# A change to a kernel

A Trainium2 kernel in raw Bass. Each change is traced through the code before it is run; then its result is given, and at the end why.

## The inputs

The reference program's inputs, by name, type and shape:

~~~text
L0_attn_x: float32 [4, 1024, 128]
L0_attn_qkv_w: float32 [128, 384]
L0_attn_qkv_b: float32 [384]
L0_attn_out_w: float32 [128, 128]
L0_attn_out_b: float32 [128]
L0_ffn_router_w: float32 [8, 128]
L0_ffn_rg: float32 [8, 128, 512]
L0_ffn_ru: float32 [8, 128, 512]
L0_ffn_rd: float32 [8, 512, 128]
L0_ffn_sg: float32 [128, 1024]
L0_ffn_su: float32 [128, 1024]
L0_ffn_sd: float32 [1024, 128]
L1_attn_ln_gamma: float32 [128]
L1_attn_ln_beta: float32 [128]
L1_attn_Wq: float32 [128, 128]
L1_attn_bq: float32 [128]
L1_attn_Wk: float32 [128, 128]
L1_attn_bk: float32 [128]
L1_attn_Wv: float32 [128, 128]
L1_attn_bv: float32 [128]
L1_attn_Wo: float32 [128, 128]
L1_attn_bo: float32 [128]
L1_attn_mu: float32 [1, 1, 1, 1]
L1_ffn_wqkv: float32 [2, 128, 1536]
L1_ffn_q_scale: float32 [2, 64]
L1_ffn_k_scale: float32 [2, 64]
L1_ffn_wo: float32 [2, 512, 128]
L1_ffn_ln_g: float32 [2, 128]
L1_ffn_ln_b: float32 [2, 128]
L1_ffn_w1: float32 [2, 128, 682]
L1_ffn_b1: float32 [2, 682]
L1_ffn_w2: float32 [2, 341, 128]
L1_ffn_b2: float32 [2, 128]
L2_attn_g: float32 [1]
L2_attn_uv_w: float32 [640, 128]
L2_attn_gamma: float32 [2, 128]
L2_attn_beta: float32 [2, 128]
L2_attn_w_rel: float32 [255]
L2_attn_o_w: float32 [128, 256]
L2_attn_res_scale: float32 [128]
L2_ffn_router_w: float32 [8, 128]
L2_ffn_wg: float32 [8, 128, 512]
L2_ffn_wu: float32 [8, 128, 512]
L2_ffn_wd: float32 [8, 512, 128]
L3_attn_Wq: float32 [128, 128]
L3_attn_Wk: float32 [128, 128]
L3_attn_Wv: float32 [128, 128]
L3_attn_Wb: float32 [16, 128]
L3_attn_Wo: float32 [128, 128]
L3_attn_conv_q: float32 [128, 4]
L3_attn_conv_k: float32 [128, 4]
L3_attn_conv_v: float32 [128, 4]
L3_attn_o_norm_w: float32 [8]
L3_ffn_W1: float32 [128, 512]
L3_ffn_b1: float32 [512]
L3_ffn_quantum_phases: float32 [512]
L3_ffn_quantum_weights_real: float32 [512]
L3_ffn_quantum_weights_imag: float32 [512]
L3_ffn_W2: float32 [512, 128]
L3_ffn_b2: float32 [128]
~~~

## The kernel

This version passes the check below. Parts that the changes do not touch are left out, as marked.

~~~python
from contextlib import ExitStack
import numpy as np
import concourse.bass as bass
from concourse import mybir
F32 = mybir.dt.float32
BF16 = mybir.dt.bfloat16
I32 = mybir.dt.int32
ALU = mybir.AluOpType
ACT = mybir.ActivationFunctionType
AX = mybir.AxisListType.X
NT = 4096
NC = 32
NB = 4
T = 1024
# ... lines 15 to 18 left out
class Signal:
    def __init__(self, sem):
        self.sem, self.n, self.at = sem, 0, {}
    def up(self, key=None, by=1):
        self.n += by
        self.at[key] = self.n
        return self.sem, by
class Rehearsal:
    def then_inc(self, sem, by):
        return self
# ... lines 29 to 36 left out
    def wait_ge(self, signal, key=LAST):
        if key is LAST:
            count = signal.n
        else:
            count = signal.at[key] if self.real else signal.at.get(key, 0)
        if self.met.get(signal, 0) < count:
            self.met[signal] = count
            if self.real:
                self.op.wait_ge(signal.sem, count)
class Banks:
    def __init__(self):
        self.of, self.until = {}, {}
    def take(self, e, bank, key, *until):
        for signal, event in self.until.get(bank, ()):
            e.wait_ge(signal, event)
        self.until[bank] = until
        self.of[key] = bank
        return bank
class Ring:
    def __init__(self, *banks):
        self.b, self.i = banks, 0
    def next(self):
        b = self.b[self.i % len(self.b)]
        self.i += 1
        return b
# ... lines 62 to 108 left out
def program(nc, a, out):
    ctx = ExitStack()
    with ctx:
        core = Core(nc, ctx)
        sb, dram, stage, sig = core.sb, core.dram, core.stage, core.sig
        PS = ctx.enter_context(nc.psum_tensor("PS", [128, 8, 512], F32))
        PM, PV, SC = sig("pe_products"), sig("pe_weighted"), sig("pe_scores")
        AC, PW = sig("act_done"), sig("act_weights")
        DV, DG = sig("dve_done"), sig("dve_gated")
# ... lines 118 to 122 left out
        XT = sb([128, NT])
# ... lines 124 to 128 left out
        def take(e, bank, key, *until):
            return core.banks.take(e, bank, key, *until)
# ... lines 131 to 163 left out
        def turn_pe(e, src, tag, ring, wait, evac, n=NC):
# ... lines 165 to 216 left out
        def attention(first, wq, wk, wv, bq, bk, bvb, wo, extra, load, row, mix=None, also=None):
            with ExitStack() as c:
# ... lines 219 to 262 left out
                def order():
# ... lines 264 to 352 left out
                def const_rows(e):
                    e.wait_ge(DV, "ones")
                    for u in range(2):
                        for lo in (KP, 64 + KP):
                            for x, (dst, src, n) in enumerate(
                                    ((Kx, consts[0], 2),) if first else
                                    ((Kx, consts[0], 1), (Kx, consts[1], 1), (Kx, consts[2], 1), (Qx, consts[3], 3))):
                                at = lo + x % 3
# ... lines 361 to 370 left out
                def pe(e):
# ... lines 372 to 391 left out
                    for what, *i in order():
# ... lines 393 to 398 left out
                        elif what == "v":
                            b, kq = i
                            bm = take(e, ring.next(), (what, *i), (DV, (what, *i)))
                            for k in range(4):
                                x0 = b * T + (4 * kq + k) * 128
# ... lines 404 to 411 left out
                        elif what == "send":
# ... lines 413 to 415 left out
                            e.op.transpose(PS[0:32, bm, 0:128], MP[:].rearrange("p s a q -> p (s a q)"),
                                           ident[:]).then_inc(*PM.up(("send", p)))
# ... lines 418 to 429 left out
                        elif what == "tile":
                            p, ps, blk, ti = i
                            u0, nu = TILES[ti]
                            bk = 3 * (n % 2)
# ... lines 434 to 488 left out
                def act(e):
# ... lines 490 to 495 left out
                    for what, *i in order():
# ... lines 497 to 520 left out
                        elif what == "tile":
                            p, ps, blk, ti = i
                            u0, nu = TILES[ti]
                            bk = 3 * (n % 2)
# ... lines 525 to 548 left out
                def dve(e):
                    def then():
                        e.wait_ge(DV)
                        return e.op
# ... lines 553 to 573 left out
                    for what, *i in order():
# ... lines 575 to 633 left out
                        elif what == "parts":
# ... lines 635 to 637 left out
                            if p:
                                e.wait_ge(PM, ("send", p - 1))
# ... lines 640 to 643 left out
                        elif what == "send":
                            p, = i
                            e.wait_ge(PM, ("send", p))
# ... lines 647 to 696 left out
                    def then():
                        e.wait_ge(PO)
                        return e.op
# ... lines 700 to 810 left out
        class Mixture:
            def __init__(self, c, c1, pre, names, router, second, slots):
# ... lines 813 to 815 left out
                self.picks = [(sb([128, NC], I32, c), sb([128, NC], I32, c), sb([128, NC], c=c)) for _ in range(2)]
# ... lines 817 to 858 left out
            def route_pe(self, e):
                e.wait_ge(RT, "route")
                for k in range(NC):
                    t = e.op.matmul(PS[:, 3, 8 * k:8 * k + 8], XT[:, 128 * k:128 * k + 128], self.rw[:], start=True,
# ... lines 863 to 903 left out
            def route_dve(self, e):
# ... lines 905 to 909 left out
                def then():
                    e.wait_ge(DV)
                    return e.op
# ... lines 913 to 1028 left out
                for k, K in enumerate((K1, K2)):
                    yield
                    dst, src, w = self.picks[k]
# ... lines 1032 to 1035 left out
                    then().tensor_scalar(p1[:], self.tok[:], float(NT * k), None, ALU.add).then_inc(*DV.up())
                    then().tensor_scalar(p2[:], m[:], 0.0, None, ALU.is_ge).then_inc(*DV.up())
                    then().tensor_tensor(p1[:], p1[:], p2[:], ALU.mult).then_inc(*DV.up())
                    then().tensor_scalar(m[:], m[:], float(SLOTS), None, ALU.add).then_inc(*DV.up())
                    then().tensor_copy(src[:], m[:]).then_inc(*DV.up())
                    then().tensor_tensor(m[:], m[:], p1[:], ALU.add).then_inc(*DV.up())
                    then().tensor_copy(dst[:], m[:]).then_inc(*DV.up("picks"))
            def send(self, e):
                e.wait_ge(GZ, "zeros")
                for ch in range(NC):
                    for dst, src, w in self.picks:
                        e.op.indirect_dma_start(
                            GX, bass.IndirectOffsetOnAxis(ap=dst[:, ch:ch + 1], axis=0), XN[:, ch, :],
                            None).then_inc(*SENT.up("rows", 16))
            def gather(self, e, RB, ch, S=DV):
                if ch >= NR:
                    e.wait_ge(S, ("row", ch - NR))
                for k, (dst, src, w) in enumerate(self.picks):
                    e.op.indirect_dma_start(
                        RB[:, ch % NR, k, :], None, GY,
                        bass.IndirectOffsetOnAxis(ap=src[:, ch:ch + 1], axis=0)).then_inc(*GR[ch % NR].up(ch, 16))
            def combine_pool(self, e, RB, ch):
                y = RB[:, ch % NR]
                e.wait_ge(GR[ch % NR], ch)
                for k, (dst, src, w) in enumerate(self.picks):
# ... lines 1061 to 1064 left out
            def combine(self, e, RB, ch):
                e.wait_ge(GR[ch % NR], ch)
                for k, (dst, src, w) in enumerate(self.picks):
# ... lines 1068 to 1071 left out
            def experts(self, also_pool=None, also_sp=None):
                ws, WE, slots, YE = self.ws, self.WE, self.slots, self.YE
                with ExitStack() as c:
# ... lines 1075 to 1078 left out
                    def order():
                        for x in range(3):
                            yield "fetch", x
                        yield "flip", 0
                        for x in range(8):
                            if x < 7:
                                yield "flip", x + 1
                            yield "up", x
                            if x:
                                yield "down", x - 1
                            if x + 3 < 8:
                                yield "fetch", x + 3
                        yield "down", 7
                    def sp(e):
# ... lines 1093 to 1095 left out
                        for what, x in order():
# ... lines 1097 to 1102 left out
                            elif what == "down":
                                e.wait_ge(AC, ("down", x))
# ... lines 1105 to 1107 left out
                                if x + slots < 8:
                                    e.wait_ge(PM, ("down", x))
                                    self.weights(e, x + slots)
                    def pe(e):
                        pairs = Ring(0, 2)
                        for what, x in order():
# ... lines 1114 to 1120 left out
                            elif what == "up":
                                e.wait_ge(DV, ("flip", x))
                                e.wait_ge(WE[x % slots], x)
                                for f in range(4):
                                    for i in range(2):
                                        b = take(e, pairs.next(), ("gu"[i], x, f), (DV if i else AC, (x, f)))
# ... lines 1127 to 1132 left out
                            elif what == "down":
                                take(e, 6, ("down", x), (AC, ("down", x)))
# ... lines 1135 to 1140 left out
                                t.then_inc(*PM.up(("down", x)))
                    def act(e):
                        for what, x in order():
                            if what == "up":
                                for f in range(4):
# ... lines 1146 to 1149 left out
                                    e.op.activation(SG[n % 3][:], PS[:, b:b + 2, 0:320], ACT.Silu).then_inc(
                                        *AC.up((x, f)))
                            elif what == "down":
                                e.wait_ge(PM, ("down", x))
                                if x > 1:
                                    e.wait_ge(GYS[x % 2], x - 2)
                                e.op.copy(YE[x % 2][:], PS[:, 6:8, :].rearrange("p a n -> p (a n)")[:, 0:640]
                                          ).then_inc(*AC.up(("down", x)))
                    def dve(e):
                        for what, x in order():
# ... lines 1160 to 1165 left out
                            elif what == "up":
                                for f in range(4):
# ... lines 1168 to 1170 left out
                                    if x > 1:
                                        e.wait_ge(PM, ("down", x - 2))
# ... lines 1173 to 1176 left out
        def shared_expert(mix, sg, su, sd, load):
            nf = 8
            with ExitStack() as c:
                H = [sb([128, nf, 512], c=c) for _ in range(2)]
                SG = [sb([128, 512], c=c) for _ in range(4)]
                mix.route_tiles(c)
                def order():
                    yield "route", 0, 0
                    for j in range(8):
                        for f in range(nf):
                            yield "up", j, f
                            i = nf * j + f
                            if i % 2 and i < 24:
                                yield ("sums" if i in (7, 11) else "route"), j, f
                        if j:
                            yield "down", j - 1, 0
                    yield "down", 7, 0
                def pe(e):
                    ring, ring2 = Ring(0, 1, 2, 4, 5), Ring(6, 7)
                    steps = mix.route_pe(e)
                    next(steps)
                    e.wait_ge(SH)
                    for what, j, f in order():
                        if what == "up":
                            xs = XT[:, 512 * j:512 * j + 512]
                            fs = slice(f * 128, (f + 1) * 128)
                            b = take(e, ring.next(), ("g", j, f), (AC, (j, f)))
                            e.op.matmul(PS[:, b, :], sg[:, fs], xs, start=True, stop=True).then_inc(
                                *PM.up(("g", j, f)))
                            b = take(e, ring.next(), ("u", j, f), (DV, (j, f)))
                            e.op.matmul(PS[:, b, :], su[:, fs], xs, start=True, stop=True).then_inc(
                                *PM.up(("u", j, f)))
                        elif what == "sums":
                            next(steps, None)
                        elif what == "down":
                            b = take(e, ring2.next(), ("d", j), (DV, ("x", j)))
                            for k in range(4):
                                for f in range(nf):
                                    e.wait_ge(DV, (j, f))
                                    t = e.op.matmul(PS[:, b, k * 128:(k + 1) * 128],
                                                    H[j % 2][:, f, k * 128:(k + 1) * 128], sd[:, f, :], start=f == 0,
                                                    stop=f == nf - 1)
                            t.then_inc(*PM.up(("d", j)))
                def act(e):
                    mix.route_act(e)
                    for what, j, f in order():
                        if what == "up":
                            i = nf * j + f
                            e.wait_ge(PM, ("g", j, f))
                            if i > 3:
                                e.wait_ge(DV, ((i - 4) // nf, (i - 4) % nf))
                            e.op.activation(SG[i % 4][:], PS[:, bank(("g", j, f)), :], ACT.Silu).then_inc(
                                *AC.up((j, f)))
                def dve(e):
                    steps = mix.route_dve(e)
                    for what, j, f in order():
                        if what == "route":
                            next(steps, None)
                        elif what == "up":
# ... lines 1236 to 1239 left out
                            e.op.tensor_tensor(H[j % 2][:, f, :], SG[(nf * j + f) % 4][:],
                                               PS[:, bank(("u", j, f)), :], ALU.mult).then_inc(*DV.up((j, f)))
                        elif what == "down":
                            e.wait_ge(PM, ("d", j))
                            xo = chunk4(X, j)
                            e.op.tensor_tensor(xo, rows4(bank(("d", j))), xo, ALU.add).then_inc(*DV.up(("x", j)))
                def pool(e):
                    e.wait_ge(DV, "picks")
                    mix.send(e)
                stage(pe=pe, act=act, dve=dve, pool=pool, sp=load, keep=["route_in", "zeros_out"])
        def norm_twice(gb, load):
            with ExitStack() as c:
                XA = sb([128, NC, 128], c=c)
                r2, n2 = sb([128, NC], c=c), sb([128, NC], c=c)
                def pe(e):
                    def wait(j):
# ... lines 1256 to 1267 left out
                def dve(e):
                    def then():
                        e.wait_ge(DV)
                        return e.op
# ... lines 1272 to 1290 left out
                    turn_dve_scaled(e, XT, "xa", gb[:, 0:1], gb[:, 1:2])
# ... lines 1292 to 1306 left out
        def local_layers(ahead):
            Y, HT = XN, XT
# ... lines 1309 to 1312 left out
            with ExitStack() as c0:
# ... lines 1314 to 1339 left out
                def masks(e):
                    e.wait_ge(BAND, "w")
                    e.op.copy(idb[:], ident[:]).then_inc(*AC.up())
                    for m in range(2):
                        for lo, at in ((0, (64, 0)), (64, (64, 128))):
                            for w in range(2):
                                e.op.copy(BB[lo:lo + 64, m, :, 64 * w:64 * w + 64],
                                          band[lo:lo + 64, m, at[w]:at[w] + 64].unsqueeze(1).broadcast_to([64, 4, 64])
# ... lines 1348 to 1361 left out
                def local_attention(l):
                    Y, HT = XN, XT
                    QKB, VB, SB = 0, 2, 3
                    MOVED = [sig(f"values_moved{i}") for i in range(3)]
                    with ExitStack() as c:
# ... lines 1367 to 1423 left out
                        def pe(e):
                            ring = Ring(5, 6, 7)
                            def turn(j):
                                b = take(e, ring.next(), ("turn", j), (AC, ("turn", j)), (DV, ("turn", j)))
# ... lines 1428 to 1435 left out
                            for what, n in rounds(("scores", 4), ("v", 0), ("pT", 5), ("out", 6), ("pv", 5), ("qkT", 3),
# ... lines 1437 to 1452 left out
                                elif what == "qkT":
                                    for o in range(2):
                                        b = take(e, ring.next(), ("qkT", n, o), (DV, ("kT", n)) if o else (AC, ("qT", n)))
# ... lines 1456 to 1479 left out
                                elif what == "pT":
                                    e.wait_ge(PO, ("p", n))
                                    for u in range(2):
                                        b = take(e, ring.next(), ("pT", n, u), (AC if u else DV, ("pT", n, u)))
# ... lines 1484 to 1487 left out
                                elif what == "pv":
                                    b = take(e, ring.next(), ("pv", n), (AC, ("oT", n)))
# ... lines 1490 to 1513 left out
                        def act(e):
# ... lines 1515 to 1521 left out
                            for what, n in rounds(("proj", 1), ("v", 1), ("root", 2), ("pT", 5), ("scores", 4), ("qkT", 3),
# ... lines 1523 to 1526 left out
                                elif what == "proj":
                                    pair = PS[:, QKB:QKB + 2, :].rearrange("p a n -> p (a n)")
# ... lines 1529 to 1531 left out
                                    e.op.copy(QK[i][:], pair).then_inc(*AC.up(("qk", n)))
# ... lines 1533 to 1568 left out
                        def dve(e):
                            def then():
                                e.wait_ge(DV)
                                return e.op
# ... lines 1573 to 1586 left out
                            for what, n in rounds(("cos", 1), ("scores", 4), ("lengths", 3), ("pT", 5), ("y", 6), ("add", 1),
# ... lines 1588 to 1597 left out
                                elif what == "cos":
                                    pair = PS[:, QKB:QKB + 2, :].rearrange("p k (h d) -> p k h d", h=8)
# ... lines 1600 to 1682 left out
                def local_ffn(l):
                    with ExitStack() as c:
                        H = [sb([128, 3, 512], c=c) for _ in range(2)]
                        SG = [sb([128, 512], c=c) for _ in range(3)]
                        def order():
                            yield "norm", 0, 0
                            yield "norm", 1, 0
                            yield "turn", 0, 0
                            yield "norm", 2, 0
                            yield "turn", 1, 0
                            for j in range(8):
                                for k in range(3):
                                    yield "up", j, k
                                if j < 5:
                                    yield "norm", j + 3, 0
                                if j < 6:
                                    yield "turn", j + 2, 0
                                if j:
                                    yield "down", j - 1, 0
                            yield "down", 7, 0
# ... lines 1703 to 1825 left out
        def layer_two():
            sc = 128.0 ** -0.5
            with ExitStack() as c:
# ... lines 1829 to 1838 left out
                mix = Mixture(c, c, "L2_ffn_", ("wg", "wu", "wd"), "L2r", True, 5)
# ... lines 1840 to 1878 left out
                        def then():
                            e.wait_ge(DV)
                            return e.op
# ... lines 1882 to 1905 left out
                def unit(bs):
                    route = bs[0] == 0
                    last = bs[-1]
                    with ExitStack() as c1:
# ... lines 1910 to 1920 left out
                        def order():
                            first = bs[0]
                            if route:
                                yield "route", 0, 0
                                yield "exp", 0, 0
                            yield "base", first, 0
                            yield "turned", first, 0
                            yield "turned", first, 1
                            if route:
                                for x in range(3):
                                    yield "route", 0, 0
                            yield "v", first, 0
                            yield "u", first, 0
                            yield "score", first, 0
                            for b in bs:
                                for jb in range(8):
                                    yield "count", b, jb
                                    yield "route", b, jb
                                    if jb < 7:
                                        yield "score", b, jb + 1
                                    yield "count", b, jb
                                    yield "route", b, jb
                                    yield "apply", b, jb
                                    if not route and jb:
                                        for ch in range(3 * jb - 3, 3 * jb):
                                            yield "row", b, ch
                                    if b < last and jb == 3:
                                        yield "base", b + 1, 0
                                    if b < last and jb in (4, 5):
                                        yield "turned", b + 1, jb - 4
                                if b < last:
                                    yield "count", b, 8
                                    yield "route", b, 8
                                    yield "v", b + 1, 0
                                    yield "count", b, 8
                                    yield "route", b, 8
                                yield "gate", b, 0
                                if b < last:
                                    yield "u", b + 1, 0
                                    yield "score", b + 1, 0
                                    yield "count", b, 8
                                    yield "route", b, 8
                                yield "out", b, 0
                            if not route:
                                for ch in range(21, NC):
                                    yield "row", last, ch
                        def sp(e):
                            if route:
                                mix.zeros(e)
                                for x in range(mix.slots):
                                    mix.weights(e, x)
                        def pool(e):
                            if route:
                                mix.zero_pool(e)
                                mix.bits_pool(e)
                                e.wait_ge(DV, "picks")
                                mix.send(e)
                            else:
                                for ch in range(NC):
# ... lines 1980 to 1982 left out
                                    mix.gather(e, RB, ch)
                        def pe(e):
                            ring = Ring(0, 1, 2) if route else Ring(0, 1, 2, 3)
                            steps = mix.route_pe(e) if route else iter(())
                            if route:
                                next(steps)
                            e.wait_ge(GC)
                            for what, b, jb in order():
                                t0 = b * T
                                if what == "count":
                                    next(steps, None)
                                elif what in ("base", "u"):
                                    for x, q in enumerate((0, 128) if what == "u" else (512, 640)):
                                        for hf in range(2):
                                            bk = take(e, ring.next(), (what, b, x, hf), (AC, (what, b, x, hf)))
                                            e.op.matmul(PS[:, bk, :], w[:, q:q + 128],
                                                        XST[:, t0 + 512 * hf:t0 + 512 * hf + 512], start=True,
                                                        stop=True).then_inc(*PM.up((what, b, x, hf)))
                                elif what == "v":
                                    for j in range(8):
                                        bk = take(e, ring.next(), ("v", b, j), (AC, ("v", b, j)))
                                        e.op.matmul(PS[:, bk, 0:256], XST[:, t0 + 128 * j:t0 + 128 * j + 128],
                                                    w[:, 256:512], start=True, stop=True).then_inc(*PM.up(("v", b, j)))
                                elif what == "score":
                                    e.wait_ge(DV, ("turned", b, 1))
                                    for hf in range(2):
                                        edge = jb < 2 and hf
                                        bk = take(e, ring.next(), ("s", b, jb, hf),
                                                  (DV, ("edge", b, jb)) if edge else (AC, ("s", b, jb, hf)))
                                        e.op.matmul(PS[:, bk, :], QKT[b % 2][:, 1, 128 * jb:128 * jb + 128],
# ... lines 2013 to 2025 left out
                                elif what == "out":
                                    for j in range(2):
                                        bk = take(e, ring.next(), ("out", b, j), (DV, ("x", b, j)))
                                        e.wait_ge(DV, ("o", b, 1))
                                        for q in range(4):
                                            cs = slice((4 * j + q) * 128, (4 * j + q + 1) * 128)
                                            for x in range(2):
                                                t = e.op.matmul(PS[:, bk, q * 128:(q + 1) * 128], OU[:, x, cs],
                                                                ow[:, x, :], start=x == 0, stop=x == 1)
                                        t.then_inc(*PM.up(("out", b, j)))
                        def act(e):
                            for what, b, jb in order():
                                if what in ("base", "u"):
# ... lines 2039 to 2043 left out
                                    for x in range(2):
                                        for hf in range(2):
                                            e.wait_ge(PM, (what, b, x, hf))
                                            e.op.activation(dst[x][:, 512 * hf:512 * hf + 512],
                                                            PS[:, bank((what, b, x, hf)), :], ACT.Silu).then_inc(
                                                *AC.up((what, b, x, hf)))
                                elif what == "exp":
                                    mix.route_act(e)
                                elif what == "v":
                                    if b > bs[0]:
                                        e.wait_ge(PM, ("apply", b - 1, 7))
                                    for j in range(8):
                                        e.wait_ge(PM, ("v", b, j))
                                        e.op.activation(V2[:, j, :], PS[:, bank(("v", b, j)), 0:256], ACT.Silu
# ... lines 2058 to 2075 left out
                        def dve(e):
                            def then():
                                e.wait_ge(DV)
                                return e.op
                            steps = mix.route_dve(e) if route else iter(())
# ... lines 2081 to 2083 left out
                            for what, b, jb in order():
                                if what == "route":
                                    next(steps, None)
# ... lines 2087 to 2123 left out
                                elif what == "row":
                                    mix.combine(e, RB, jb)
                                    row_stats(e, jb)
                            for _ in steps:
                                pass
# ... lines 2129 to 2137 left out
                mix.experts(residual)
                unit([3])
        def delta_net(ffn):
            C = 4
            NG = T // C
            G = 8
            NGR = NG // G
            HALF = NG // 2
            with ExitStack() as c:
                KL = sb([128, 8, C, NG], c=c)
                QL = sb([128, 8, C, NG], c=c)
                WV = sb([128, 12, C, NG], c=c)
# ... lines 2150 to 2158 left out
                with ExitStack() as c1:
                    cv = sb([128, 3, 4], c=c1)
                    WC = sb([128, 3, 4, 128], c=c1)
                    BO = sb([128, 16], c=c1)
                    SP = sb([128, 3, T], c=c1)
                    GN = sb([128, 6, NG], c=c1)
                    NBt = sb([128, C, NG], c=c1)
                    NH, SQ = XNf[:, 2 * T:3 * T], XNf[:, 3 * T:4 * T]
                    EB = EQ[:, 512:1024].rearrange("p (b f) -> p b f", b=NB)
                    ffn.b2 = EQ[:, 0:128]
                    PR = QL[:].rearrange("p d c n -> p (d c n)")
                    WB = PR[:, 8 * T - 512:8 * T].rearrange("p (b f) -> p b f", b=NB)
                    w = SP[:, 2, 0:528]
                    DG = GN[:].rearrange("p a n -> p (a n)").rearrange("p (k j f) -> p k j f", k=3, j=4)
                    ones = NBt[:, 0, 0:128]
                    TMK = XNf[:, 0:8 * NG].rearrange("p (d n) -> p d n", d=8)
                    TMV = NH.rearrange("p (d n) -> p d n", d=4)
                    work = [(k, b) for k in (1, 2, 0) for b in range(NB)]
                    FT = [sig(f"front_in{i}") for i in range(3)]
                    at = {1: 0, 2: 3, 3: 5}
                    def pair(b):
                        return PS[:, b:b + 2, :].rearrange("p a n -> p (a n)")
                    def load_delta(e):
                        e.op.dma_start(w, a["L3w"]).then_inc(*CW.up("w", 16))
                        e.op.dma_start(cv[:], a["L3c"]).then_inc(*CW.up("w", 16))
# ... lines 2184 to 2189 left out
                    norm_stage(X, XN, 1e-5, "n3", XT, counted=True, also_sp=load_delta)
                    def sp(e):
                        for n, (k, b) in enumerate(work):
                            e.wait_ge(AC, ("silu", n))
# ... lines 2194 to 2199 left out
                    def pe(e):
                        e.wait_ge(DV, "diagonals")
                        e.wait_ge(AC, "diagonals")
                        for k in range(3):
                            e.op.matmul(PS[:, k, :], ones, DG[:, k].rearrange("p j f -> p (j f)"), start=True,
                                        stop=True).then_inc(*PM.up(("taps", k)))
# ... lines 2206 to 2212 left out
                        def gram():
                            e.wait_ge(DV, ("products", 3))
                            e.wait_ge(AC, "sqrt")
                            for x in range(3):
                                for b in range(NB):
                                    y = 6 * NG * b + 512 * x
                                    t = e.op.matmul(PS[:, 5 + x, :], EB[:, b, :], PR[:, y:y + 512], start=b == 0,
                                                    stop=b == NB - 1)
                            t.then_inc(*PM.up("gram"))
                        e.wait_ge(DV, "taps")
                        for n, (k, b) in enumerate(work):
                            bk = 2 * (n % 2)
                            take(e, bk, ("p", n), (AC, ("silu", n)))
                            for j in (3, 2, 1, 0):
                                s = 3 - j
                                for hf in range(2):
                                    lo = 0 if hf else s
                                    x0 = T * b + 512 * hf - s
                                    t = e.op.matmul(PS[:, bk + hf, lo:512], WC[:, k, j, :], XT[:, x0 + lo:x0 + 512],
                                                    start=j == 3, stop=j == 0)
                            t.then_inc(*PM.up(("p", n)))
                            if n == 3:
                                e.wait_ge(DV, "heads")
                                for b2 in range(NB):
                                    squares(b2, XNf[:, T * b2:T * b2 + T])
                                gram()
                            if n == 4:
                                e.wait_ge(AC, "gram")
                                for hf in range(2):
                                    for bb in range(NB):
                                        t = e.op.matmul(PS[:, 4 + hf, :], WB[:, bb, :],
                                                        XT[:, T * bb + 512 * hf:T * bb + 512 * hf + 512], start=bb == 0,
# ... lines 2245 to 2251 left out
                    def act(e):
                        e.wait_ge(CW)
                        for k in range(3):
                            for j in (1, 3):
                                e.op.activation(DG[:, k, j, :], ident[:], ACT.Copy, scale=cv[:, k, j:j + 1]).then_inc(
                                    *AC.up("diagonals"))
                        ffn.theta_act(e)
                        for n, (k, b) in enumerate(work):
                            e.wait_ge(PM, ("p", n))
                            if n == 2:
                                e.wait_ge(DV, "heads")
                            if n > 2:
                                e.wait_ge(FT[n % 3], n - 3)
                                if work[n - 3][0] == 1:
                                    e.wait_ge(DV, ("products", n - 3))
                                if work[n - 3][0] < 2:
                                    e.wait_ge(AC, ("square", n - 3))
                            e.op.activation(SP[:, n % 3, :].rearrange("p (c n) -> p c n", c=C),
                                            pair(2 * (n % 2)).rearrange("p (n c) -> p c n", c=C), ACT.Silu).then_inc(
                                *AC.up(("silu", n)))
                            if k == 1:
                                e.wait_ge(AC, ("silu", n))
                                e.op.activation(XNf[:, T * b:T * b + T], SP[:, n % 3, :], ACT.Square).then_inc(
                                    *AC.up(("square", n)))
                            elif k == 0:
                                if n > 8:
                                    e.wait_ge(PM, ("n2", n - 1))
                                e.wait_ge(AC, ("silu", n))
                                e.op.activation(SQ, SP[:, n % 3, :], ACT.Square).then_inc(*AC.up(("square", n)))
                            if n == 3:
                                e.wait_ge(PM, ("n2", 3))
                                e.op.activation(RK[:], pair(4), ACT.Sqrt).then_inc(*AC.up("sqrt"))
# ... lines 2284 to 2286 left out
                            if n == 4:
                                e.wait_ge(PM, "beta")
                                e.op.activation(BL[:].rearrange("p (c n) -> p c n", c=C),
                                                pair(4).rearrange("p (n c) -> p c n", c=C), ACT.Sigmoid).then_inc(
                                    *AC.up("beta"))
                    def dve(e):
                        def then():
                            e.wait_ge(DV)
                            return e.op
# ... lines 2296 to 2301 left out
                        for k in range(3):
                            for j in (0, 2):
                                e.op.tensor_scalar(DG[:, k, j, :], ident[:], cv[:, k, j:j + 1], None, ALU.mult
                                                   ).then_inc(*DV.up("diagonals"))
                        for k in (1, 2, 0):
                            e.wait_ge(PM, ("taps", k))
                            wk = w[:, 128 * k:128 * k + 128]
                            rows = PS[:, k, :].rearrange("p (j f) -> p j f", j=4)
                            if k < 2:
                                e.op.tensor_tensor(WC[:, k], rows, wk.unsqueeze(1).broadcast_to([128, 4, 128]),
                                                   ALU.mult).then_inc(*DV.up("taps"))
                                continue
                            for m in range(2):
                                by_head = [t.rearrange("p j (x m d) -> p j m x d", m=2, d=4)[:, :, m] for t in
                                           (rows, wk.unsqueeze(1).broadcast_to([128, 4, 128]))]
                                e.op.tensor_tensor(
                                    WC[:, 2, :, 64 * m:64 * m + 64].rearrange("p j (x d) -> p j x d", d=4), by_head[0],
                                    by_head[1], ALU.mult).then_inc(*DV.up("taps"))
                        for b in range(NB):
                            for m in range(2):
                                e.op.tensor_copy(EB[:, b, halves(b, m)], BO[:]).then_inc(*DV.up("heads"))
                                e.op.tensor_copy(WB[:, b, halves(b, m)], w[:, 512:528]).then_inc(*DV.up("heads"))
                        ffn.theta_dve(e)
                        for b in range(NB):
                            k = SP[:, b % 3, :]
                            e.wait_ge(AC, ("silu", b))
                            for o in (1, 2, 3):
                                lo = 6 * NG * b + NG * at[o]
                                e.op.tensor_tensor(PR[:, lo:lo + NG * (C - o)], k[:, NG * o:T], k[:, 0:NG * (C - o)],
                                                   ALU.mult).then_inc(*DV.up(("products", b)))
                        e.wait_ge(AC, "sqrt")
                        e.op.tensor_scalar(RK[:], RK[:], 1e-6, None, ALU.max).then_inc(*DV.up())
# ... lines 2334 to 2342 left out
                        for o in (1, 2, 3):
                            gn = GN[:, at[o]:at[o] + C - o, :]
# ... lines 2345 to 2350 left out
                        def solve(lo, hi, tm):
                            for j in range(C - 1):
                                for i in range(j + 1, C):
                                    g = GN[:, at[i - j] + j, :].unsqueeze(1).broadcast_to([128, hi - lo, NG])
# ... lines 2355 to 2366 left out
                        then().tensor_scalar(EQ[:], pair(4), 1e-12, 8e-6, ALU.max, ALU.mult).then_inc(*DV.up("squares"))
# ... lines 2368 to 2400 left out
                PIECES = ((0, HALF), (HALF, HALF + 96), (HALF + 96, NG))
# ... lines 2402 to 2406 left out
                for j in range(7):
                    when.setdefault(4 * j + 4, []).append(("down", 0, j))
# ... lines 2409 to 2438 left out
                def pe(e):
                    e.wait_ge(DV, "pairs")
                    e.wait_ge(FW)
                    def product(i, b, stop):
                        j, k = i // 4, i % 4
                        return e.op.matmul(PS[:, b, :], w1[:, 128 * k:128 * k + 128], XT[:, 512 * j:512 * j + 512],
# ... lines 2445 to 2458 left out
                    def down(j):
# ... lines 2460 to 2477 left out
                    def proj(x, b):
                        n = (PIECES[x][1] - PIECES[x][0]) * C // 128
                        if x < 2:
                            bk = take(e, 6 + b % 2 if x else 4, ("proj", x, b), (DV, ("x", x, b)))
                            at_ = 0
                        else:
                            bk, at_ = 4, 128 * b
# ... lines 2485 to 2488 left out
                        for q in range(n):
                            lo = tokens(x).start + 128 * q
                            t = e.op.matmul(PS[:, bk, at_ + q * 128:at_ + (q + 1) * 128], OF[:, b, lo:lo + 128], wo[:],
# ... lines 2492 to 2494 left out
                    for g in range(NGR):
                        hidden(g)
                        for what, x, b in when.get(g, ()):
                            if what == "proj":
                                proj(x, b)
                            elif what == "down":
                                down(b)
# ... lines 2502 to 2505 left out
                    down(7)
# ... lines 2507 to 2599 left out
                    def then():
                        e.wait_ge(DV)
                        return e.op
# ... lines 2603 to 2695 left out
                    def then():
                        e.wait_ge(PO)
                        return e.op
# ... lines 2699 to 2743 left out
                def then():
                    e.wait_ge(DV)
                    return e.op
# ... lines 2747 to 2766 left out
        with ExitStack() as c:
# ... lines 2768 to 2773 left out
            with ExitStack() as c1:
                mix = Mixture(c, c1, "L0_ffn_", ("rg", "ru", "rd"), "L0r", False, 8)
# ... lines 2776 to 2869 left out
def _layouts(a):
# ... lines 2871 to 2876 left out
    bq, bk = b[0:128], b[128:256]
# ... lines 2878 to 2914 left out
~~~

## The check

Each version is built for the chip and then run in the instruction-level simulator with its race detector on. The run must end, and the outputs must be finite and agree with the reference within bounds. A version can fail by a data race, a semaphore race, a deadlock, NaN or inf, wrong values, a read of memory that it has not written, or a refusal by the build. The simulator fills memory that was never written with NaN and refuses most reads of bytes that still belong to an earlier tile.

## Change 1, to the kernel above

~~~diff
--- before.py
+++ after.py
@@ -1041,12 +1041,14 @@
                     then().tensor_tensor(m[:], m[:], p1[:], ALU.add).then_inc(*DV.up())
                     then().tensor_copy(dst[:], m[:]).then_inc(*DV.up("picks"))
             def send(self, e):
+                e.wait_ge(DV, "picks")
                 e.wait_ge(GZ, "zeros")
                 for ch in range(NC):
                     for dst, src, w in self.picks:
                         e.op.indirect_dma_start(
                             GX, bass.IndirectOffsetOnAxis(ap=dst[:, ch:ch + 1], axis=0), XN[:, ch, :],
                             None).then_inc(*SENT.up("rows", 16))
+                        yield
             def gather(self, e, RB, ch, S=DV):
                 if ch >= NR:
                     e.wait_ge(S, ("row", ch - NR))
@@ -1244,8 +1246,18 @@
                             xo = chunk4(X, j)
                             e.op.tensor_tensor(xo, rows4(bank(("d", j))), xo, ALU.add).then_inc(*DV.up(("x", j)))
                 def pool(e):
-                    e.wait_ge(DV, "picks")
-                    mix.send(e)
+                    sends = mix.send(e)
+                    for what, j, f in order():
+                        if what == "up" and nf * j + f >= 18:
+                            e.wait_ge(PM, ("g", j, f))
+                            next(sends, None)
+                        elif what == "down" and j:
+                            if j < 7:
+                                e.wait_ge(PM, ("u", j + 1, nf - 1))
+                            for _ in range(3):
+                                next(sends, None)
+                    for _ in sends:
+                        pass
                 stage(pe=pe, act=act, dve=dve, pool=pool, sp=load, keep=["route_in", "zeros_out"])
         def norm_twice(gb, load):
             with ExitStack() as c:
~~~

### Trace

1. The diff, hunk by hunk.
 - Hunk 1, `Mixture.send`: adds `e.wait_ge(DV, "picks")` at the head and a `yield` after each indirect DMA. It touches signals DV, GZ and SENT, DRAM GX, SBUF XN, and `self.picks`. The body is 32 chunks by 2 picks, 64 DMAs.
 - Hunk 2, `shared_expert`'s `pool`: replaces `e.wait_ge(DV, "picks")` and `mix.send(e)` by a walk over `order()` that waits on PM keys `("g", j, f)` and `("u", j + 1, nf - 1)` and draws from the generator, then drains it.
 - No buffer, bank, tag or shape is added.

2. What does the `yield` do to `send`? A Python function containing `yield` returns a generator when called. Nothing of its body runs, neither `e.wait_ge(GZ, "zeros")` nor `e.op.indirect_dma_start(`, until something calls `next` or iterates. Every caller therefore has to draw from it, and the callers are taken one at a time.

3. First caller, `shared_expert.pool`. `sends = mix.send(e)` creates the generator. `order()` gives "route", then ups with i = 8j + f. For i = 0 to 17 pool does nothing. At i = 18 (j = 2, f = 2) it waits PM ("g", 2, 2), and the first `next` runs the two waits and issues ch 0, pick 0. At i = 19 the same call issues ch 0, pick 1.
 - By i = 63 there have been 46 draws from ups.
 - "down" with j = 1 to 7 draws 3 each, 21 in all. The total is 67, against 64 yields.
 - `next(sends, None)` swallows exhaustion, and `for _ in sends: pass` empties any remainder. All 64 DMAs are issued here.

4. Could the new PM waits be for keys that never arrive? pe emits `PM.up(("g", j, f))` and `PM.up(("u", j, f))` for every j in 0..7 and f in 0..7. "down" with j = 1 asks for ("u", 2, 7). The order yields "down", j after all ups of j + 1, so that product is already behind it in pe's program; for j = 6 it is ("u", 7, 7), which exists. For j = 7 the wait is skipped. Every key exists.

5. Can pool's waits close a cycle? Pool waits DV "picks", GZ "zeros" and PM. The printed waits of pe are on SH, AC, DV and what `route_pe` holds; act waits PM and DV; dve's printed waits include PM, with some lines left out. None of the printed waits in this stage is on SENT. "picks" comes from dve's "route" steps: one at the start, then odd i below 24 except 7 and 11. The last is at i = 23, while pool sits inside its first `next` near i = 18. Pool blocking there stops nobody on pe, so pe and dve go on to i = 23 and beyond. No cycle appears.

6. Are the operands and ordering of the first caller's DMAs still good? `dst[:, ch:ch + 1]` is written by `then().tensor_copy(dst[:], m[:]).then_inc(*DV.up("picks"))` for k = 0 and 1. `at["picks"]` keeps the later count, so the wait covers both. The zero fill is covered by GZ "zeros" before the first DMA. XN is read later than before; the printed dve writes in this stage go to H, X and the tiles of `route_dve`, and pe reads XT and H. The printed lines show no write of XN here. The generator is finished inside the pool program of this stage, so SENT's total is unchanged: 64 times 16.

7. Second caller: who else uses `send`? In `layer_two`'s `unit`, `pool` holds, under `if route:`,
 `mix.zero_pool(e)`, `mix.bits_pool(e)`, `e.wait_ge(DV, "picks")`, `mix.send(e)`.
 Here `mix = Mixture(c, c, "L2_ffn_", ("wg", "wu", "wd"), "L2r", True, 5)`, the same class. No hunk touches this line. The question is whether anything iterates the returned generator. The statement is a bare expression; its value is dropped, and the next printed line is the `else:` branch. `zero_pool` and `bits_pool` are likewise called bare, but the diff does not change them.

8. Consequence in layer two. With the generator discarded, none of the 64 scatters of `XN[:, ch, :]` into GX is built for layer two, and pool's wait on GZ "zeros" is gone with them. Layer two's GX then holds what was put there before: the zeros that `mix.zeros(e)` on sp concerns, or older rows from the first mixture. Neither is the set of layer-two token rows chosen by `dst`.

9. Does the build or the run stop there instead? SENT is a closure name, not a member of `self`, and its key "rows" is also set by the first mixture's 64 increments. If the left-out fetch lines wait on SENT, its count may still be the first mixture's, already reached, and the wait is satisfied or skipped through `met`. So a missing key is not shown, and neither is an endless wait. How `stage` treats signals at its end lies in omitted lines, so a refusal or hang cannot be built from the print.

10. Could a race be met first? The lost `e.wait_ge(GZ, "zeros")` ordered the zero fill before the scatter. The Trainium skill's DMA page states that two DMAs through the same engine are not ordered and that only the completion semaphore orders them. If the expert fetch of GX rested solely on the chain zeros, scatter, SENT, it could now overlap the zero fill. But the zeros are issued in the sp of `unit`'s route stage, and the fetch belongs to the separate `mix.experts(residual)`. Whether the stage boundary waits for GZ is in left-out lines. A race stays possible, not established.

11. What the values become. `experts` in layer two reads expert input rows that were never scattered; "up" and "down" compute on them, act copies the result to YE, and the rows reach GY. Then `gather` fetches GY by `src` for all 32 chunks and `combine` mixes them with the weights. With zero input, `ACT.Silu` gives 0 and its product is 0, so layer two's routed contribution vanishes; with stale rows it belongs to other tokens. Both are finite. GX was written before, so NaN fill is not indicated.

12. Weighing. The interleaving in `shared_expert` closes: 67 draws cover 64 DMAs, and the drain loop backs it. The certain fault is the unchanged bare `mix.send(e)` in `layer_two`, which becomes a no-op on every schedule and drops the routed tokens. The most likely first failure is finite, wrong outputs; a race on GX with the zero fill is the lesser possibility.

Verdict before the run: it gives wrong values (chance of passing: 3 in 100).

### Result

The version failed with a data race.

~~~text
RaceCondition: Single-core race (core 0)
READ(scr10) without proper synchronization with prior op WRITE(scr10) that updates zeros_out to 48, but this READ only waited on zeros_out >= 32. Both are SDMA packets (numbered per (queue, engine) ring, over the whole run, in the order their producers registered them): prior is packets on HWDGE queue of SP (qSPDynamicHW) engines 0,1,2,3,4,5,6,7,8,9,10,11,12,13,14,15 (#1059 on engine 0); current is packets on HWDGE queue of SP (qSPDynamicHW) engines 0,1,2,3,4,5,6,7,8,9,10,11,12,13,14,15 (#1076 on engine 0): same ring (engine 0), but no packet from #1059 up to (not including) #1076 carries DMB, [cut]
Prior Instruction I-32070 :  SP DMACopy wait:S[pool_done]>=600 out=[dt.float32@scr10_set:[[128, 128], [16384, 40], [1, 128]]] in=[dt.float32@t279_set:[[128, 128], [0, 40], [1, 128]]] queue=qSPDynamicHW mode=Copy oob_is_err=True cce_op=AluOpType.bypass single_packet=False ant_dge_precooked=True  update:S[zeros_out]+=16
Current Instruction I-32783 :  SP DMACopy out=[dt.float32@t313_set:[[640, 128], [128, 5], [1, 128]]] in=[dt.float32@scr10_set:[[128, 128], [16384, 5], [1, 128]]] queue=qSPDynamicHW mode=Copy oob_is_err=True cce_op=AluOpType.bypass single_packet=False ant_dge_precooked=True  update:S[group_in0]+=16
~~~

## Trying a fix

Steps 7, 8 and 10 found it. The prior zero-fill write of scr10, I-32070, brings zeros_out to 48. The read I-32783, which updates group_in0, is ordered only after 32: the discarded generator lost the GZ wait and the scatters. Layer two's pool must exhaust it.

~~~diff
--- before.py
+++ after.py
@@ -1987,5 +1987,6 @@
                                 mix.bits_pool(e)
                                 e.wait_ge(DV, "picks")
-                                mix.send(e)
+                                for _ in mix.send(e):
+                                    pass
                             else:
                                 for ch in range(NC):
~~~

The loop runs the whole generator body, so layer two again waits for the zero fill and issues its 64 scatters in the old order, with their SENT counts. The repeated wait for "picks" adds nothing, because `met` already holds the count. What remains is the spread-out sending in `shared_expert`, whose 67 draws and waits close in the trace; a left-out access to XN or GX could still clash there. That risk is small. Chance of passing: 93 in 100.

The patched version passed the check.

The pass confirms that draining the generator in layer two removes the reported race, and it bears out both changed callers in the simulator; the patched version was not run on a chip. The patch cures the fault, adds no order beyond what the helper held before, and gives up nothing of the change. That `zeros_out` is the signal GZ was inferred, since its definition is left out; the waits of layer two's expert fetch are left out too, so how it was ordered after the scatters is inferred as well. The printed lines show no third caller of `send`.

## Why change 1 failed

A helper that contains `yield` does nothing until it is drawn from: that is Python semantics, read from the code. Before the change, the plain call in layer two's Pool program built the wait on GZ "zeros" and the scatters behind it, which likely carried the order on to the expert fetch through SENT. The Trainium skill's DMA page says that one engine and queue do not order a read after an earlier write; a completion wait does. On a chip (not run) the fill and the read are unordered by that page, and in any case layer two's routed rows are never scattered, so results would be wrong there too.

The trace in hindsight. Step 7 found the cause, and step 8 saw that the wait on GZ "zeros" goes with it. The slip is in steps 10 and 12: the missing order was seen, then called "possible, not established" and ranked below wrong values. Step 10 left open whether a stage boundary waits for GZ. The printed `keep=["route_in", "zeros_out"]` in `shared_expert` names what is likely that very signal (the definition of GZ is not printed) as one treated specially across a stage. That is a hint against a boundary wait, though layer two's own call to `stage` is not printed.

The ranking was also off: the race detector stops during the run, while wrong values show only when outputs are compared. So the loss of a wait, where nothing else is shown to order the two DMAs, outranks the finite error that the same fault causes.

Step 9's reading, that a wait on SENT may already be met by the first mixture's count, fits the message, which shows no hang. The counts of step 3 hold, and the patched version, which keeps that interleaving, passed.

To carry over. When a change puts `yield` into a helper, list every caller and check that each one draws from it as far as it needs the helper's work. For a caller that does not, ask which waits inside the helper ordered other queues' DMAs. Where nothing else is shown to order them, rank that race before the wrong values.
